# A change to a kernel

A Trainium2 kernel in raw Bass for eight cores. Each change is traced through the code before it is run; then its result is given, and at the end why.

## The inputs

From the reference program:

~~~python
kernel_name = 'mk_macaron_d1_jaxref_1024_b3c9ea'
~~~

The reference program's inputs, by name, type and shape, before any split over the cores:

~~~text
L0_attn_x: float32 [8, 2048, 1024]
L0_attn_w_qkv: float32 [3072, 1024]
L0_attn_b_qkv: float32 [3072]
L0_attn_w_out: float32 [1024, 1024]
L0_attn_b_out: float32 [1024]
L0_ffn_wqkv: float32 [2, 1024, 1536]
L0_ffn_q_scale: float32 [2, 64]
L0_ffn_k_scale: float32 [2, 64]
L0_ffn_wo: float32 [2, 512, 1024]
L0_ffn_ln_g: float32 [2, 1024]
L0_ffn_ln_b: float32 [2, 1024]
L0_ffn_w1: float32 [2, 1024, 5460]
L0_ffn_b1: float32 [2, 5460]
L0_ffn_w2: float32 [2, 2730, 1024]
L0_ffn_b2: float32 [2, 1024]
~~~

## The kernel

This version passes the check below. Parts that the changes do not touch are left out, as marked.

~~~python
import numpy as np
import ml_dtypes
from contextlib import ExitStack
import concourse.bass as bass
import concourse.mybir as mybir
from concourse.bass_utils import run_bass_kernel_spmd
F32 = mybir.dt.float32
BF16 = mybir.dt.bfloat16
AF = mybir.ActivationFunctionType
ALU = mybir.AluOpType
AX = mybir.AxisListType
BF = ml_dtypes.bfloat16
T = 2048
D = 1024
NT = 16
NF = 8
# ... lines 17 to 19 left out
HID = 2730
NH = 22
# ... lines 22 to 24 left out
ST_LN0 = 0
ST_RES = 5
ST_LIN = 6
ST_LN2 = 7
ST_FIN = 12
def st_attn(cl):
    return (1 if cl < 2 else 4) + 2 * cl
def st_mlp(cl):
    return st_attn(cl) + 1
def rot_tables():
# ... lines 35 to 41 left out
    scale = base[None, :] ** power[:, None]
# ... lines 43 to 61 left out
def mask_t_lin():
    k = np.arange(128)[:, None]
    q = np.arange(128)[None, :]
# ... lines 65 to 70 stand in the diff
    def __init__(self, nc, base, tag):
        self.nc, self.off, self.tag = nc, base, tag
    def put(self, name, shape, dtype):
        size = int(np.prod(shape[1:])) * np.dtype(mybir.dt.np(dtype)).itemsize
        t = self.nc.alloc_sbuf_tensor_at(f"{self.tag}_{name}", list(shape), dtype, offset=self.off)
        self.off += (size + 31) & ~31
        return t
SEMS = """const cpp cmask b1z
# ... lines 79 to 85 stand in the diff
    def __init__(self):
        self.es = ExitStack()
# ... lines 88 to 97 left out
    def din(self, name, shape, dtype):
        return self.nc.dram_tensor(name, list(shape), dtype, kind="ExternalInput").ap()
    def declare(self):
# ... lines 101 to 112 left out
        self.fw1 = self.din("fw1", [2, 1024, 5460], F32)
        self.fb1 = self.din("fb1", [2, 5460], F32)
        self.fw2 = self.din("fw2", [2, 2730, 1024], F32)
        self.fb2 = self.din("fb2", [2, 1024], F32)
        self.c_ident = self.din("c_ident", [128, 128], BF16)
        self.c_identf = self.din("c_identf", [128, 128], F32)
        self.c_maskf = self.din("c_maskf", [128, 640], BF16)
        self.c_maskl = self.din("c_maskl", [128, 128], BF16)
# ... lines 121 to 126 stand in the diff
        base = (nc.sbuf_base + 31) & ~31
        p = Region(nc, base, "c")
        self.X = p.put("X", [128, NT * D], F32)
        self.ident = p.put("ident", [128, 128], BF16)
        self.identf = p.put("identf", [128, 128], F32)
        self.maskf = p.put("maskf", [128, 640], BF16)
        self.maskl = p.put("maskl", [128, 128], BF16)
        self.onesb = p.put("onesb", [1, 128], BF16)
        self.lg_pp = p.put("lg", [128, 16], F32)
# ... lines 136 to 142 stand in the diff
        self.eps5, self.nhalf, self.tiny = (self.cc[:, i:i + 1] for i in range(3))
# ... lines 144 to 149 stand in the diff
        self.cs = a.put("cs", [128, NT * 64], BF16)
        self.cq = a.put("cq", [128, 4, NT * 64], BF16)
        self.qsb = a.put("qsb", [128, 4, 64], BF16)
        self.qsrow = a.put("qsrow", [1, 128], BF16)
        self.xs = a.put("xs", [128, 2, NF, 129], BF16)
        self.cast = a.put("cast", [128, 2, D], BF16)
# ... lines 156 to 163 left out
        self.c1 = a.put("c1", [128, 2, 512], F32)
        self.c2 = a.put("c2", [128, 2, 512], F32)
# ... lines 166 to 184 stand in the diff
        self.S = q.put("S", [128, 2, 520], F32)
        self.Sb = q.put("Sb", [128, 2, 520], BF16)
# ... lines 187 to 190 left out
        self.ln1 = q.put("ln1", [128, NF, QN * 128], BF16)
        self.lncast = q.put("lncast", [128, 2, D], BF16)
        self.wst = q.put("wst", [128, 1024], BF16)
        self.wt = q.put("wt", [128, NF, 512], BF16)
# ... lines 195 to 203 left out
        for r in (n, a, m, q):
            if r.off > nc.sbuf_top:
                raise MemoryError(f"{r.tag} ends at {r.off}")
        self.PT = es.enter_context(nc.psum_tensor("PT", [128, 1024], BF16))
        self.PS = es.enter_context(nc.psum_tensor("PS", [128, 3584], F32))
        bank = [self.PS[:, 512 * i:512 * (i + 1)] for i in range(7)]
# ... lines 210 to 224 stand in the diff
    def xt(self, t):
        return self.X[:, t * D:(t + 1) * D]
    def sp(self, e):
        s = self.sems
        e.dma_start(out=self.ident[:], in_=self.c_ident).then_inc(s["cmask"], 16)
# ... lines 230 to 236 stand in the diff
        for cl in range(4):
            if cl == 2:
# ... lines 239 to 242 left out
            self.wait_stage(e, st_attn(cl))
            for i in range(4):
# ... lines 245 to 256 stand in the diff
        for t in range(NT):
            if t >= 3:
                e.wait_ge(s["fin"], n * NT + t - 2)
            e.dma_start(out=self.xio[:, t % 3, :], in_=src[t * 128:(t + 1) * 128, :]).then_inc(s[f"xio{t % 3}"], 16)
# ... lines 261 to 263 left out
    def pool(self, e):
        nc, s = self.nc, self.sems
        e.wait_ge(s["b1z"], 2)
        with nc.allow_non_contiguous_dma("small"):
# ... lines 268 to 279 stand in the diff
            self.pool_attn(e, cl)
            self.pool_mlp(e, cl)
    def pool_attn(self, e, cl):
        s, l = self.sems, cl % 2
        self.wait_stage(e, st_attn(cl))
        for f in range(NF):
# ... lines 286 to 288 left out
        e.dma_start(out=self.qsrow[:, 0:64], in_=self.fqs[l].unsqueeze(0)).then_inc(s["qsr"], 16)
        e.dma_start(out=self.qsrow[:, 64:128], in_=self.fks[l].unsqueeze(0)).then_inc(s["qsr"], 16)
        for t in range(NT):
            g = cl * NT + t
            for qi in range(2):
# ... lines 294 to 297 left out
                c1v = self.c1[:, qi, :].rearrange("p (h u) -> p h u", u=64)
                tc = self.cq[:, 2 * qi, t * 64:(t + 1) * 64].unsqueeze(1).broadcast_to([128, 8, 64])
# ... lines 300 to 332 stand in the diff
        e.dma_start(out=self.abrow[:], in_=self.ab_qkv.unsqueeze(0)).then_inc(s["abr"], 16)
        e.dma_start(out=self.aorow[:], in_=self.ab_out.unsqueeze(0)).then_inc(s["aor"], 16)
        for qr in range(4):
# ... lines 336 to 340 left out
            for i in range(NF):
                w = qr * NF + i
# ... lines 343 to 345 left out
    def pe(self, e):
        s = self.sems
        e.wait_ge(s["cmask"], 64)
        e.wait_ge(s["const"], 1)
        for cl in range(4):
# ... lines 351 to 354 left out
    def pe_attn(self, e, cl):
        s = self.sems
        PT, ident = self.PT, self.ident
# ... lines 358 to 361 left out
        for t in range(NT):
# ... lines 363 to 372 left out
            else:
                e.wait_ge(s["res"], 2 * g)
            for gi, (reg, done) in enumerate(((self.pq, "q"), (self.pk, "k"), (self.pv, "v"))):
                for fc in range(NF):
                    off = 1 if fc < 4 else 0
# ... lines 378 to 407 left out
            for c in range(4):
                i = e.transpose(PT[:, c * 128:(c + 1) * 128], self.otm[:, ts, c * 128:(c + 1) * 128], ident[:])
# ... lines 410 to 413 left out
            for oh, reg in enumerate((self.pq, self.pk)):
                for c in range(4):
                    i = e.matmul(reg, self.ofm[:, ts, c * 128:(c + 1) * 128], self.wo[:, c, oh * 512:(oh + 1) * 512],
# ... lines 417 to 473 stand in the diff
        e.wait_ge(s["abr"], 16)
        e.wait_ge(s["aor"], 16)
        for qr in range(4):
            for tt in range(QN):
                n = qr * QN + tt
                e.wait_ge(s["lnout"], NT + n + 1)
                if tt:
                    e.wait_ge(s["ln1"], n)
                for fc in range(NF):
                    i = e.transpose(PT[:, fc * 128:(fc + 1) * 128], self.lncast[:, tt % 2, fc * 128:(fc + 1) * 128], ident[:])
# ... lines 484 to 515 left out
            for tt in range(QN):
                tg, ts = qr * QN + tt, tt % 2
                if tt == 0:
                    e.wait_ge(s["l_wo"], (qr + 1) * NF)
# ... lines 520 to 550 left out
                for oh in range(2):
                    for fc in range(NF):
                        e.matmul(self.ds[oh], self.lofm[:, fc * 128:(fc + 1) * 128], self.woT[:, fc, oh * 512:(oh + 1) * 512],
                                 start=(fc == 0), stop=False)
                    e.matmul(self.ds[oh], self.onesb[:], self.aorow[0:1, oh * 512:(oh + 1) * 512],
                             start=False, stop=True).then_inc(s["l_out"], 1)
    def dve(self, e):
        s = self.sems
        self.nch = 0
        e.memset(self.b1a_pp[:], 0.0).then_inc(s["b1z"], 1)
        e.memset(self.b1g_pp[:], 0.0).then_inc(s["b1z"], 1)
        e.memset(self.eps5, 1e-5)
        e.memset(self.nhalf, -0.5)
# ... lines 564 to 573 stand in the diff
                self.dve_lin(e)
                for t in range(NT):
# ... lines 576 to 580 left out
    def chain(self, e, ins):
        self.nch += 1
        ins.then_inc(self.sems["vch"], 1)
        e.wait_ge(self.sems["vch"], self.nch)
# ... lines 585 to 587 left out
    def dve_ln(self, e, n, src, dst):
        s = self.sems
        sc, qc, nm, rs = self.ln_cols(n)
        e.wait_ge(s["lnsq"], n + 1)
        e.reduce_sum(qc, self.scr[:], axis=AX.X).then_inc(s["lnred"], 1)
        self.chain(e, e.reduce_sum(sc, src, axis=AX.X))
        self.chain(e, e.tensor_scalar(nm, sc, -1.0 / D, None, ALU.mult))
        self.chain(e, e.tensor_mul(rs, nm, nm))
        e.scalar_tensor_tensor(qc, qc, 1.0 / D, rs, ALU.mult, ALU.subtract).then_inc(s["lnvar"], 1)
        e.wait_ge(s["lnrs"], n + 1)
        i = e.tensor_scalar(dst, src, nm, rs, ALU.add, ALU.mult)
        i.then_inc(s["lnout"], 1)
        return i
    def dve_res(self, e, n):
        s = self.sems
# ... lines 603 to 606 left out
    def dve_attn(self, e, cl):
        s = self.sems
        PT = self.PT
# ... lines 610 to 618 left out
        for i4 in range(4):
            e.wait_ge(s["cst"], 16 * (cl * 4 + i4 + 1))
# ... lines 621 to 623 left out
            e.tensor_tensor(ov, tv, qv, ALU.mult).then_inc(s["mkt"], 1)
# ... lines 625 to 627 left out
        for t in range(NT):
# ... lines 629 to 647 left out
            for qi, reg in enumerate((self.pq, self.pk)):
                if g:
                    e.wait_ge(s["c1"], 2 * g - 1 + qi)
                e.tensor_tensor(self.qn[:, qi, :].rearrange("p (h u) -> p h u", u=64),
                                reg.rearrange("p (h u) -> p h u", u=64),
                                rss[:, qi * 8:qi * 8 + 8].unsqueeze(2).broadcast_to([128, 8, 64]), ALU.mult).then_inc(s["qn"], 1)
            for qi in range(2):
# ... lines 655 to 660 left out
                e.tensor_tensor(c2v[:, :, 32:64], qnv[:, :, 0:32], ts1, ALU.mult).then_inc(s["c2"], 1)
            for qi, (dst, tr, done) in enumerate(((self.qf[:, ts, :], "qT", "qf"), (self.kf[:, t % 6, :], "kT", "kf"))):
# ... lines 663 to 666 left out
                e.tensor_copy(dst, PT[:, qi * 512:(qi + 1) * 512]).then_inc(s[done], 1)
            for h in range(FH):
# ... lines 669 to 671 left out
                e.reduce_max(self.stat[:, acol:acol + 1], self.sreg[h % 2][:, 0:m * 128], axis=AX.X, negate=True).then_inc(s["mx"], 1)
                e.wait_ge(s["pT"], hh + 1)
                e.tensor_tensor(self.at[:, h % 2, 0:m * 128], PT[:, 0:m * 128], self.maskf[:, (5 - m) * 128:640],
                                ALU.mult).then_inc(s["at"], 1)
# ... lines 676 to 678 left out
            e.tensor_copy(self.ofm[:, ts, :], PT[:, 0:512]).then_inc(s["ofm"], 1)
            for oh, reg in enumerate((self.pq, self.pk)):
                e.wait_ge(s["wo_mm"], 2 * g + oh + 1)
                xo = self.X[:, t * D + oh * 512:t * D + (oh + 1) * 512]
# ... lines 683 to 752 stand in the diff
        e.memset(self.S[:, 1, :], 0.0)
        e.memset(self.Sb[:, 1, :], 0.0).then_inc(s["l_Sb"], 1)
        for i4 in range(QN):
            e.memset(self.v1l[:, i4, :].rearrange("p (h u) -> p h u", u=65)[:, :, 64:65], 1.0)
        for qr in range(4):
            for tt in range(QN):
# ... lines 759 to 761 left out
                e.tensor_copy(self.ln1[:, :, tt * 128:(tt + 1) * 128],
                              PT[:].rearrange("p (cc u) -> p cc u", u=128)).then_inc(s["ln1"], 1)
            for og in range(6):
                for i4 in range(4):
# ... lines 766 to 769 left out
                    e.tensor_copy(self.wt[:, :, i4 * 128:(i4 + 1) * 128],
                                  PT[:].rearrange("p (cc u) -> p cc u", u=128)).then_inc(s["lw"], 1)
                for tt in range(QN):
# ... lines 773 to 775 left out
                    if og < 4:
# ... lines 777 to 779 left out
                        dst = self.qtm if og < 2 else self.ktm
                        e.scalar_tensor_tensor(dst[:, tt, (og % 2) * 512:(og % 2) * 512 + 512], ps, 0.0, self.eexp[:],
                                               ALU.max, ALU.add).then_inc(s["l_qk"], 1)
# ... lines 783 to 786 left out
            for i8 in range(NF):
                e.wait_ge(s["l_woT"], qr * NF + i8 + 1)
                e.tensor_copy(self.woT[:, :, i8 * 128:(i8 + 1) * 128],
                              PT[:].rearrange("p (cc u) -> p cc u", u=128)).then_inc(s["l_wo"], 1)
            for tt in range(QN):
                tg, ts = qr * QN + tt, tt % 2
                e.wait_ge(s["lqT"], tg + 1)
                e.tensor_copy(self.lqf[:, ts, :], PT[:]).then_inc(s["lqf"], 1)
                e.wait_ge(s["lkT"], tg + 1)
                e.tensor_copy(self.lkf[:, ts, :], PT[:]).then_inc(s["lkf"], 1)
                So, Sn = (tg + 1) % 2, tg % 2
                for h in range(LH):
                    hh, nq = tg * LH + h, h % 2
                    e.wait_ge(s["l_at"], hh + 1)
                    e.tensor_tensor(self.lat[:, h % 3, :], self.atr[h % 3], self.maskl[:], ALU.mult).then_inc(s["l_atm"], 1)
                    e.wait_ge(s["l_av"], hh + 1)
                    e.tensor_scalar(self.nrc[:, nq * 2:nq * 2 + 1], self.lav[nq][:, 64:65], 1e-6, None, ALU.add).then_inc(s["l_nr"], 1)
# ... lines 804 to 806 left out
                for hf in range(2):
                    e.tensor_tensor(self.S[:, Sn, hf * 260:hf * 260 + 260], self.ds[hf][:, 0:260],
                                    self.S[:, So, hf * 260:hf * 260 + 260], ALU.add).then_inc(s["l_S"], 1)
# ... lines 810 to 814 left out
                e.tensor_copy(self.lofm[:], PT[:]).then_inc(s["l_ofm"], 1)
                for oh in range(2):
                    e.wait_ge(s["l_out"], 2 * tg + oh + 1)
                    xo = self.X[:, tg * D + oh * 512:tg * D + (oh + 1) * 512]
                    i = e.tensor_tensor(xo, self.ds[oh], xo, ALU.add)
                    i.then_inc(s["l_res"], 1)
    def act(self, e):
        s = self.sems
# ... lines 823 to 825 left out
        for cl in range(4):
# ... lines 827 to 832 left out
    def act_ln(self, e, n, src, ready):
        s = self.sems
        sc, qc, nm, rs = self.ln_cols(n)
# ... lines 836 to 838 left out
        e.activation(self.scr[:], src, AF.Square).then_inc(s["lnsq"], 1)
        e.wait_ge(s["lnvar"], n + 1)
        e.activation(sc, qc, AF.Ln, bias=self.eps5).then_inc(s["lnln"], 1)
        e.wait_ge(s["lnln"], n + 1)
        e.activation(rs, sc, AF.Exp, scale=self.nhalf).then_inc(s["lnrs"], 1)
    def act_attn(self, e, cl):
        s = self.sems
        self.wait_stage(e, st_attn(cl))
        for t in range(NT):
# ... lines 848 to 855 left out
            e.activation(rss[:, 16:32], rss[:, 0:16], AF.Ln, bias=self.tiny).then_inc(s["rln"], 1)
            e.wait_ge(s["rln"], g + 1)
            e.activation(rss[:, 0:16], rss[:, 16:32], AF.Exp, scale=self.nhalf).then_inc(s["rn"], 1)
            for h in range(FH):
# ... lines 860 to 862 left out
                e.activation(self.ex[:, h % 2, 0:m * 128], self.sreg[h % 2][:, 0:m * 128], AF.Exp,
                             bias=self.stat[:, acol:acol + 1]).then_inc(s["ex"], 1)
                e.wait_ge(s["rc"], hh + 1)
                e.activation(self.otm[:, ts, h * 64:(h + 1) * 64], self.avr[h % 2][:, 0:64], AF.Copy,
# ... lines 867 to 897 stand in the diff
        for qr in range(4):
            for tt in range(QN):
                self.act_ln(e, NT + qr * QN + tt, self.xt(qr * QN + tt), self.stage_end(ST_LIN))
            for k in range(qr * 16, qr * 16 + 16):
                e.wait_ge(s["l_emin"], k + 1)
                e.activation(self.eexp[:], self.emin[:], AF.Exp).then_inc(s["l_eexp"], 1)
            for tg in range(qr * QN, qr * QN + QN):
                for h in range(LH):
                    hh, nq = tg * LH + h, h % 2
                    e.wait_ge(s["l_rc"], hh + 1)
                    e.activation(self.lotm[:, h * 64:(h + 1) * 64], self.lav[nq][:, 0:64], AF.Copy,
                                 scale=self.nrc[:, nq * 2 + 1:nq * 2 + 2]).then_inc(s["l_otm"], 1)
# ... lines 910 to 914 left out
def kernel(L0_attn_x, L0_attn_w_qkv, L0_attn_b_qkv, L0_attn_w_out, L0_attn_b_out,
# ... lines 916 to 946 left out
    res = run_bass_kernel_spmd(mk.nc, in_maps, core_ids=list(range(8)))
    return np.stack([res.results[c]["y"] for c in range(8)], axis=0)
~~~

## The check

Each version is built for the chip and then run in the instruction-level simulator with its race detector on. The run must end, and the outputs must be finite and agree with the reference within bounds. A version can fail by a data race, a semaphore race, a deadlock, NaN or inf, wrong values, a read of memory that it has not written, or a refusal by the build. The simulator fills memory that was never written with NaN and refuses most reads of bytes that still belong to an earlier tile. The race detector takes semaphore waits and drains, with what follows from them, as order. Queue order serves between TensorE's matmuls and transposes, except in the row-tile case below; on another engine it does not order a compute instruction's write after an earlier compute instruction's read, whatever the distance. It also counts as data races, when nothing orders them, two engines on one PSUM bank and 32-partition quadrant, reads included; two matmuls from different row tiles of one tiling mode into one bank and quadrant; and two Pool instructions in which different Q7 cores both read or both write the same 16 partitions, the cores being counted from each operand's start partition. A wait on an engine's compute instruction covers its earlier compute instructions. Most reads of SBUF or PSUM bytes last written under another tensor's name are refused, padding included.

## Change 1, to the kernel above

~~~diff
--- before.py
+++ after.py
@@ -65,6 +65,12 @@
     return (k <= q).astype(np.float32).astype(BF)
 def wj_of(j):
     return min(128, HID - 128 * j)
+W1B = 4
+UNITS = [(j, 0) for j in range(3)] + [(j, 1) for j in range(3)] + [(j, th) for j in range(3, NH) for th in range(2)]
+NU = len(UNITS)
+LN_TILE = {1: (2, 0), 2: (2, 2), 4: (3, 0), 5: (3, 2)}
+def unit_end(nw):
+    return nw // NH * NU + UNITS.index((nw % NH, 1)) + 1
 def ktiles(t):
     return list(range(max(0, t - 4), t + 1))
 class Region:
@@ -79,7 +85,7 @@
 xio0 xio1 xio2 lnsq lnred lnvar lnln lnrs lnout spill yout
 wqkv wo qsr cst qsp qscp mkt cast xs_T xs q k v sq ssq rln rn qn c1 c2 qpb qT qf kT kf
 sc mx ex pT at av rc otm oT ofm wo_mm res
-m_sq m_sum sh m_cm m_ln m_rs m_mr mrsh nrm nT ln2 w1_0 w1_1 pa pg abf gelu h2 w2 w2mm w2t tb m_res bnd
+m_st m_sh m_var m_ln m_rs nrmA nrmB nT ln2d ln2a bnd w1_0 w1_1 w1_2 w1_3 w2 mm1 gelu h2 mm2 m_res b2in b2hi b2lo b2out
 abr aor l_sz lT ln1 lw_T lw l_p l_emin l_eexp l_qk wst l_woT l_wo l_wst2 lqT lqf lkT lkf l_at l_atm l_av l_nr l_rc l_otm l_ds l_S l_Sb l_oT l_ofm l_out l_res
 vch x1in fin""".split()
 class MK:
@@ -121,6 +127,7 @@
         self.c_tabs = [self.din(n, [128, NT * 64], BF16) for n in ("c_csq", "c_sxq", "c_csk", "c_sxk")]
         self.y = nc.dram_tensor("y", [T, D], F32, kind="ExternalOutput").ap()
         self.x2_spill = nc.dram_tensor("x2spill", [T, D], F32, kind="Internal").ap()
+        self.b2hl = nc.dram_tensor("b2hl", [2, 2, D], BF16, kind="Internal").ap()
         self.sems = {n: self.es.enter_context(nc.semaphore("s_" + n)) for n in SEMS}
     def place(self):
         nc, es = self.nc, self.es
@@ -136,7 +143,6 @@
         self.lb_pp = p.put("lb", [128, 16], F32)
         self.b1a_pp = p.put("b1a", [128, 2 * NH], F32)
         self.b1g_pp = p.put("b1g", [128, 2 * NH], F32)
-        self.b2_pp = p.put("b2", [128, 16], F32)
         self.stat = p.put("stat", [128, 128], F32)
         self.scr = p.put("scr", [128, 1024], F32)
         self.cc = p.put("cc", [128, 4], F32)
@@ -144,6 +150,8 @@
         work = p.off
         n = Region(nc, work, "n")
         self.xio = n.put("xio", [128, 3, D], F32)
+        self.b2f = n.put("b2f", [2, D], F32)
+        self.b2h = n.put("b2h", [2, 2, D], BF16)
         a = Region(nc, work, "a")
         self.wqkv = a.put("wqkv", [128, NF, 1536], BF16)
         self.wo = a.put("wo", [128, 4, 1024], BF16)
@@ -166,19 +174,18 @@
         self.rn = a.put("rn", [128, 4, 32], F32)
         self.qpb = a.put("qpb", [128, 2, 512], BF16)
         m = Region(nc, work, "m")
-        self.st2 = m.put("st2", [128, 64], F32)
-        self.sh2 = m.put("sh2", [128, 32], F32)
-        self.cm = m.put("cm", [128, 32], F32)
-        self.mr = m.put("mr", [128, 64], F32)
-        self.nrm = m.put("nrm", [128, 2, D], BF16)
+        self.Q = m.put("Q", [128, 4, NT, 2], F32)
+        self.bst = m.put("bst", [128, 2, 12], F32)
+        self.mu = m.put("mu", [128, 4, 8], F32)
+        self.rs = m.put("rs", [128, 4, 8], F32)
+        self.dif = m.put("dif", [128, 4, 8], F32)
+        self.nrm = m.put("nrm", [128, 4, D], BF16)
         self.ln2 = m.put("ln2", [128, NF, 1025], BF16)
         self.bnd = m.put("bnd", [128, NF, 1], BF16)
         self.h2 = m.put("h2", [128, NH, 1024], BF16)
-        self.w1b = m.put("w1b", [128, 2, NF, 256], BF16)
-        self.abf = m.put("abf", [128, 2, 512], BF16)
-        self.gbf = m.put("gbf", [128, 2, 512], BF16)
-        self.wof = m.put("wof", [128, NH, 128], BF16)
-        self.w2t = m.put("w2t", [128, 1024], F32)
+        self.w2b = m.put("w2b", [128, NH, 1024], BF16)
+        self.w1b = m.put("w1b", [128, W1B, NF, 256], BF16)
+        self.gbf = m.put("gbf", [128, 3, 512], BF16)
         q = Region(nc, work, "l")
         self.abrow = q.put("abrow", [1, 3072], BF16)
         self.aorow = q.put("aorow", [1, 1024], BF16)
@@ -210,15 +217,16 @@
         self.sreg = [self.PS[:, 0:640], self.PS[:, 1024:1664]]
         self.pq, self.pk, self.pv = bank[4], bank[5], bank[6]
         self.avr = [self.pv[:, 0:65], self.pq[:, 0:65]]
-        self.pa, self.pg = bank[0:2], bank[2:4]
+        self.pa, self.pg = bank[0:3], bank[3:6]
+        self.pt2 = [self.PT, bank[6].bitcast(BF16)]
         self.lp = bank[0:3]
         self.ds = bank[0:2]
         self.atr = [b[:, 0:128] for b in bank[2:5]]
         self.lav = [b[:, 0:65] for b in bank[5:7]]
     def stage_end(self, k):
-        return {ST_LN0 + 1: ("lnout", NT), 2: ("res", 32), 3: ("m_res", 128), 4: ("res", 64), ST_RES: ("m_res", 256),
+        return {ST_LN0 + 1: ("lnout", NT), 2: ("res", 32), 3: ("m_res", 32), 4: ("res", 64), ST_RES: ("m_res", 64),
                 ST_LIN: ("fin", NT), ST_LN2: ("l_res", 2 * NT), ST_LN2 + 1: ("lnout", 3 * NT), 9: ("res", 96),
-                10: ("m_res", 384), 11: ("res", 128), ST_FIN: ("m_res", 512)}[k]
+                10: ("m_res", 96), 11: ("res", 128), ST_FIN: ("m_res", 128)}[k]
     def wait_stage(self, e, k):
         name, count = self.stage_end(k)
         e.wait_ge(self.sems[name], count)
@@ -230,7 +238,13 @@
         e.dma_start(out=self.identf[:], in_=self.c_identf).then_inc(s["cmask"], 16)
         e.dma_start(out=self.maskf[:], in_=self.c_maskf).then_inc(s["cmask"], 16)
         e.dma_start(out=self.maskl[:], in_=self.c_maskl).then_inc(s["cmask"], 16)
+        e.dma_start(out=self.b2f[:], in_=self.fb2).then_inc(s["b2in"], 16)
         for t in range(NT):
+            if t == 4:
+                e.wait_ge(s["b2hi"], 1)
+                e.wait_ge(s["b2lo"], 1)
+                for k in range(2):
+                    e.dma_start(out=self.b2hl[:, k, :], in_=self.b2h[:, k, :]).then_inc(s["b2out"], 16)
             if t >= 3:
                 e.wait_ge(s["lnout"], t - 2)
             e.dma_start(out=self.xio[:, t % 3, :], in_=self.x_in[t * 128:(t + 1) * 128, :]).then_inc(s[f"xio{t % 3}"], 16)
@@ -245,12 +259,24 @@
                 if cl * 4 + i:
                     e.wait_ge(s["mkt"], cl * 4 + i)
                 e.dma_start(out=self.cs[:], in_=self.c_tabs[i]).then_inc(s["cst"], 16)
+            self.sp_mlp(e, cl)
         e.wait_ge(s["spill"], 16 * NT)
         self.sp_reload(e, 1, self.x2_spill)
         for t in range(NT):
             e.wait_ge(s["fin"], NT + t + 1)
             e.dma_start(out=self.y[t * 128:(t + 1) * 128, :], in_=self.xt(t)).then_inc(s["yout"], 16)
         e.wait_ge(s["yout"], 16 * NT)
+    def sp_mlp(self, e, cl):
+        s, Q = self.sems, self.Q
+        for b in range(4):
+            t0, t1 = 4 * b, 4 * b + 4
+            e.wait_ge(s["m_st"], cl * (NT + 1) + 1 + min(t1 + 1, NT))
+            e.dma_start(out=Q[0:127, 1, t0:t1, :], in_=Q[1:128, 0, t0:t1, :]).then_inc(s["m_sh"], 16)
+            up = min(t1, NT - 1)
+            e.dma_start(out=Q[127:128, 1, t0:up, :], in_=Q[0:1, 0, t0 + 1:up + 1, :]).then_inc(s["m_sh"], 16)
+            e.dma_start(out=Q[1:128, 2, t0:t1, :], in_=Q[0:127, 3, t0:t1, :]).then_inc(s["m_sh"], 16)
+            dn = max(t0, 1)
+            e.dma_start(out=Q[0:1, 2, dn:t1, :], in_=Q[127:128, 3, dn - 1:t1 - 1, :]).then_inc(s["m_sh"], 16)
     def sp_reload(self, e, n, src):
         s = self.sems
         self.wait_stage(e, ST_FIN if n else ST_RES)
@@ -268,12 +294,12 @@
             for l in range(2):
                 for dst, src in ((self.lg_pp[:, l * 8:(l + 1) * 8], self.flng[l].rearrange("(c p) -> p c", p=128)),
                                  (self.lb_pp[:, l * 8:(l + 1) * 8], self.flnb[l].rearrange("(c p) -> p c", p=128)),
-                                 (self.b2_pp[:, l * 8:(l + 1) * 8], self.fb2[l].rearrange("(c p) -> p c", p=128)),
                                  (self.b1a_pp[:, l * NH:l * NH + 21], self.fb1[l, 0:2688].rearrange("(c p) -> p c", p=128)),
                                  (self.b1a_pp[0:42, l * NH + 21:l * NH + 22], self.fb1[l, 2688:2730].unsqueeze(1)),
                                  (self.b1g_pp[:, l * NH:l * NH + 21], self.fb1[l, 2730:5418].rearrange("(c p) -> p c", p=128)),
-                                 (self.b1g_pp[0:42, l * NH + 21:l * NH + 22], self.fb1[l, 5418:5460].unsqueeze(1))):
+                                 (self.b1g_pp[64:106, l * NH + 21:l * NH + 22], self.fb1[l, 5418:5460].unsqueeze(1))):
                     e.dma_start(out=dst, in_=src, allow_slow_non_contiguous=True).then_inc(s["cpp"], 16)
+        e.wait_ge(s["b2out"], 32)
         for cl in range(4):
             if cl == 2:
                 self.pool_lin(e)
@@ -300,33 +326,43 @@
                 e.tensor_tensor(c1v, qnv, tc, ALU.mult).then_inc(s["c1"], 1)
     def pool_mlp(self, e, cl):
         s, l = self.sems, cl % 2
-        for c in range(4):
-            if c == 0:
-                e.wait_ge(s["m_sum"], NT * (cl + 1))
-            src = (self.st2[0:127, 32:48], self.st2[0:127, 48:64], self.st2[127:128, 32:47], self.st2[127:128, 48:63])[c]
-            dst = (self.sh2[1:128, 0:16], self.sh2[1:128, 16:32], self.sh2[0:1, 1:16], self.sh2[0:1, 17:32])[c]
-            e.dma_start(out=dst, in_=src).then_inc(s["sh"], 16)
-        e.wait_ge(s["m_rs"], cl + 1)
-        e.dma_start(out=self.mr[0:127, 32:64], in_=self.mr[1:128, 0:32]).then_inc(s["mrsh"], 16)
-        e.dma_start(out=self.mr[127:128, 32:47], in_=self.mr[0:1, 1:16]).then_inc(s["mrsh"], 16)
-        e.dma_start(out=self.mr[127:128, 48:63], in_=self.mr[0:1, 17:32]).then_inc(s["mrsh"], 16)
-        for g in range(2):
-            cg = cl * 2 + g
-            for j in range(NH):
-                wj, n = wj_of(j), cg * NH + j
-                if j >= 2:
-                    e.wait_ge(s["pg"], 2 * (n - 1))
-                e.dma_start(out=self.w1b[:, j % 2, :, 0:wj],
-                            in_=self.fw1[l, :, 128 * j:128 * j + wj].rearrange("(a p) h -> p a h", p=128)).then_inc(s[f"w1_{j % 2}"], 16)
-                e.dma_start(out=self.w1b[:, j % 2, :, 128:128 + wj],
-                            in_=self.fw1[l, :, HID + 128 * j:HID + 128 * j + wj].rearrange("(a p) h -> p a h", p=128)).then_inc(s[f"w1_{j % 2}"], 16)
-            for of in range(8):
-                n = cg * 8 + of
-                if n:
-                    e.wait_ge(s["w2mm"], 2 * n)
-                e.dma_start(out=self.wof[:, 0:21, :],
-                            in_=self.fw2[l, 0:2688, of * 128:(of + 1) * 128].rearrange("(j p) o -> p j o", p=128)).then_inc(s["w2"], 16)
-                e.dma_start(out=self.wof[0:42, 21, :], in_=self.fw2[l, 2688:HID, of * 128:(of + 1) * 128]).then_inc(s["w2"], 16)
+        self.wait_stage(e, st_mlp(cl))
+        nw = self.pool_w1(e, cl, 0, W1B)
+        for b in range(2):
+            self.pool_nrm(e, cl, b)
+        for j in range(NH):
+            nw = self.pool_w1(e, cl, nw, W1B + j + 1)
+            wj = wj_of(j)
+            e.dma_start(out=self.w2b[0:wj, j, :], in_=self.fw2[l, 128 * j:128 * j + wj, :]).then_inc(s["w2"], 16)
+        e.dma_start(out=self.w2b[42:44, NH - 1, :], in_=self.b2hl[l]).then_inc(s["w2"], 16)
+        nw = self.pool_w1(e, cl, nw, NH + W1B)
+        self.pool_nrm(e, cl, 2)
+        self.pool_nrm(e, cl, 3)
+        self.pool_w1(e, cl, nw, 2 * NH)
+    def pool_w1(self, e, cl, nw, upto):
+        s, l = self.sems, cl % 2
+        w1v = self.fw1[l].rearrange("(a p) (two h) -> p a two h", p=128, two=2)
+        while nw < upto:
+            j, slot = nw % NH, nw % W1B
+            wj = wj_of(j)
+            if nw >= W1B:
+                e.wait_ge(s["mm1"], cl * 2 * NU + unit_end(nw - W1B))
+            dst = self.w1b[:, slot, :, 0:256 if wj == 128 else 128].rearrange("p a (two h) -> p a two h", two=2)
+            for k in range(2):
+                e.dma_start(out=dst[:, :, k, 0:wj], in_=w1v[:, :, k, 128 * j:128 * j + wj]).then_inc(s[f"w1_{slot}"], 16)
+            nw += 1
+        return nw
+    def pool_nrm(self, e, cl, b):
+        s = self.sems
+        n = cl * 4 + b
+        e.wait_ge(s["m_rs"], n + 1)
+        if b:
+            e.wait_ge(s["nT"], 4 * n)
+        for i4 in range(4):
+            t = 4 * b + i4
+            i = e.tensor_scalar(self.nrm[:, i4, 512:1024], self.X[:, t * D + 512:(t + 1) * D],
+                                self.mu[:, b, 4 + i4:5 + i4], self.rs[:, b, 4 + i4:5 + i4], ALU.subtract, ALU.mult)
+        i.then_inc(s["nrmB"], 1)
     def pool_lin(self, e):
         s = self.sems
         self.wait_stage(e, ST_LIN)
@@ -417,57 +453,81 @@
                                  start=(c == 0), stop=(c == 3))
                 i.then_inc(s["wo_mm"], 1)
     def pe_mlp(self, e, cl):
-        s, PT, ident = self.sems, self.PT, self.ident
+        s = self.sems
+        for k in range(4):
+            self.pe_lnpair(e, cl, 0, k)
         for g in range(2):
             cg = cl * 2 + g
+            for u, (j, th) in enumerate(UNITS):
+                if g == 0 and u == 3:
+                    self.pe_lnpair(e, cl, 1, 3)
+                wj, r = wj_of(j), g * (NU + 8) + u
+                nw = g * NH + j
+                e.wait_ge(s[f"w1_{nw % W1B}"], 32 * self.w1_loads(cl, nw))
+                if u >= 3:
+                    e.wait_ge(s["h2"], cg * NU + u - 2)
+                elif g:
+                    e.wait_ge(s["m_res"], 2 * (cg * 8 - 2 + u))
+                if g == 0 and th == 0:
+                    self.wait_ln2(e, cl, 0)
+                elif th and u <= 3:
+                    self.wait_ln2(e, cl, 2 * g + 1)
+                elif g:
+                    self.wait_ln2(e, cl, 2)
+                w = self.w1b[:, nw % W1B, :, :]
+                if wj == 128:
+                    self.pe_w1(e, self.pa[r % 3], w[:, :, 0:128], th)
+                    self.pe_w1(e, self.pg[r % 3], w[:, :, 128:256], th).then_inc(s["mm1"], 1)
+                else:
+                    self.pe_w1(e, self.pa[r % 3][0:64 + wj, :], w[:, :, 0:64 + wj], th).then_inc(s["mm1"], 1)
+                if g == 0 and u < 3:
+                    self.pe_lnpair(e, cl, 1, u)
             for tt in range(8):
-                n = cg * 8 + tt
-                e.wait_ge(s["nrm"], n + 1)
-                if tt or g:
-                    e.wait_ge(s["ln2"], n)
-                for fc in range(NF):
-                    i = e.transpose(PT[:, fc * 128:(fc + 1) * 128], self.nrm[:, tt % 2, fc * 128:(fc + 1) * 128], ident[:])
-                i.then_inc(s["nT"], 1)
-            e.wait_ge(s["ln2"], (cg + 1) * 8)
-            for j in range(NH):
-                wj, n = wj_of(j), cg * NH + j
-                e.wait_ge(s[f"w1_{j % 2}"], 32 * (cg * 11 + j // 2 + 1))
-                for th in range(2):
-                    if j:
-                        e.wait_ge(s["abf"], 2 * n - 1 + th)
-                    elif g:
-                        e.wait_ge(s["m_res"], 64 * cg)
-                    for fc in range(NF):
-                        off = (1 if fc < 4 else 0) + th * 512
-                        i = e.matmul(self.pa[th][0:wj, :], self.w1b[:, j % 2, fc, 0:wj], self.ln2[:, fc, off:off + 512],
-                                     start=(fc == 0), stop=(fc == NF - 1))
-                    i.then_inc(s["pa"], 1)
-                    if j:
-                        e.wait_ge(s["gelu"], 2 * n - 1 + th)
-                    for fc in range(NF):
-                        off = (1 if fc < 4 else 0) + th * 512
-                        i = e.matmul(self.pg[th][0:wj, :], self.w1b[:, j % 2, fc, 128:128 + wj], self.ln2[:, fc, off:off + 512],
-                                     start=(fc == 0), stop=(fc == NF - 1))
-                    i.then_inc(s["pg"], 1)
-            e.wait_ge(s["h2"], 2 * NH * (cg + 1))
-            for of in range(8):
-                n = cg * 8 + of
-                e.wait_ge(s["w2"], 32 * (n + 1))
-                for th in range(2):
-                    if of:
-                        e.wait_ge(s["w2t"], 2 * n - 1 + th)
-                    for j in range(NH):
-                        wj = wj_of(j)
-                        i = e.matmul(self.pa[th], self.wof[0:wj, j, :], self.h2[0:wj, j, th * 512:(th + 1) * 512],
+                r = g * (NU + 8) + NU + tt
+                if tt < 3:
+                    e.wait_ge(s["h2"], cg * NU + NU - 2 + tt)
+                else:
+                    e.wait_ge(s["m_res"], 2 * (cg * 8 + tt - 2))
+                if tt == 0:
+                    e.wait_ge(s["w2"], 16 * (NH + 1) * (cl + 1))
+                for j in range(NH):
+                    kj = 128 if j < NH - 1 else wj_of(j) + 2
+                    if tt == 0 and j == NH - 1:
+                        e.wait_ge(s["h2"], (cg + 1) * NU)
+                    for oh, reg in enumerate((self.pa[r % 3], self.pg[r % 3])):
+                        i = e.matmul(reg, self.h2[0:kj, j, tt * 128:(tt + 1) * 128], self.w2b[0:kj, j, oh * 512:(oh + 1) * 512],
                                      start=(j == 0), stop=(j == NH - 1))
-                    i.then_inc(s["w2mm"], 1)
-                for tt in range(8):
-                    k = n * 8 + tt
-                    if tt % 4 == 0:
-                        e.wait_ge(s["w2t"], 2 * n + tt // 4 + 1)
-                    if of or tt >= 2:
-                        e.wait_ge(s["m_res"], k - 1)
-                    e.transpose(self.pg[tt % 2][:, 0:128], self.w2t[:, tt * 128:(tt + 1) * 128], self.identf[:]).then_inc(s["tb"], 1)
+                i.then_inc(s["mm2"], 1)
+                if g == 0 and tt in LN_TILE:
+                    b, k = LN_TILE[tt]
+                    self.pe_lnpair(e, cl, b, k)
+                    self.pe_lnpair(e, cl, b, k + 1)
+    def pe_w1(self, e, reg, w, th):
+        for fc in range(NF):
+            off = (1 if fc < 4 else 0) + th * 512
+            i = e.matmul(reg, w[:, fc, :], self.ln2[:, fc, off:off + 512], start=(fc == 0), stop=(fc == NF - 1))
+        return i
+    def w1_loads(self, cl, nw):
+        return cl * len(range(nw % W1B, 2 * NH, W1B)) + nw // W1B + 1
+    def wait_ln2(self, e, cl, b):
+        s = self.sems
+        n = 2 * (cl * 4 + b + 1)
+        e.wait_ge(s["ln2d"], n)
+        e.wait_ge(s["ln2a"], n)
+    def pe_lnpair(self, e, cl, b, k):
+        s = self.sems
+        n = cl * 4 + b
+        if k == 0:
+            e.wait_ge(s["nrmA"], n + 1)
+            e.wait_ge(s["nrmB"], n + 1)
+        if 4 * n + k >= 2:
+            e.wait_ge(s[("ln2d", "ln2a")[k % 2]], 2 * n + k // 2)
+        for f2 in range(2):
+            for i4 in range(4):
+                fc = 2 * k + f2
+                i = e.transpose(self.pt2[k % 2][:, (f2 * 4 + i4) * 128:(f2 * 4 + i4 + 1) * 128],
+                                self.nrm[:, i4, fc * 128:(fc + 1) * 128], self.ident[:])
+        i.then_inc(s["nT"], 1)
     def pe_lin(self, e):
         s, PT, ident = self.sems, self.PT, self.ident
         self.wait_stage(e, ST_LIN)
@@ -564,10 +624,14 @@
         e.memset(self.tiny, 1e-24)
         e.memset(self.onesb[:], 1.0).then_inc(s["const"], 1)
         e.wait_ge(s["cmask"], 64)
+        e.wait_ge(s["b2in"], 16)
+        e.tensor_copy(self.b2h[:, 0, :], self.b2f[:]).then_inc(s["b2hi"], 1)
+        e.wait_ge(s["b2hi"], 1)
+        e.tensor_tensor(self.b2h[:, 1, :], self.b2f[:], self.b2h[:, 0, :], ALU.subtract).then_inc(s["b2lo"], 1)
         for t in range(NT):
             e.wait_ge(s[f"xio{t % 3}"], self.xio_count(0, t))
             i = self.dve_ln(e, t, self.xio[:, t % 3, :], self.xt(t))
-        e.wait_ge(s["cpp"], 16 * 14)
+        e.wait_ge(s["cpp"], 16 * 12)
         for cl in range(4):
             if cl == 2:
                 self.dve_res(e, 0)
@@ -683,70 +747,98 @@
                 i = e.tensor_tensor(xo, reg, xo, ALU.add)
                 i.then_inc(s["res"], 1)
     def dve_mlp(self, e, cl):
-        s, l, PT = self.sems, cl % 2, self.PT
-        st2, sh2, cm, mr = self.st2, self.sh2, self.cm, self.mr
+        s, l = self.sems, cl % 2
         self.wait_stage(e, st_mlp(cl))
-        e.memset(mr[:], 0.0)
-        e.memset(sh2[0:1, :], 0.0)
-        for t in range(NT):
-            e.reduce_sum(st2[:, t:t + 1], self.X[:, t * D:t * D + 512], axis=AX.X)
-            e.wait_ge(s["m_sq"], 2 * (cl * NT + t + 1))
-            e.reduce_sum(st2[:, 32 + t:33 + t], self.X[:, t * D + 512:(t + 1) * D], axis=AX.X).then_inc(s["m_sum"], 1)
-        e.wait_ge(s["sh"], 64 * (cl + 1))
-        e.wait_ge(s["m_sum"], NT * (cl + 1))
-        self.chain(e, e.tensor_add(cm[:], st2[:, 0:32], sh2[:]))
-        self.chain(e, e.tensor_scalar(mr[:, 0:16], cm[:, 0:16], -1.0 / D, None, ALU.mult))
-        self.chain(e, e.tensor_mul(mr[:, 16:32], mr[:, 0:16], mr[:, 0:16]))
-        e.scalar_tensor_tensor(mr[:, 32:48], cm[:, 16:32], 1.0 / D, mr[:, 16:32], ALU.mult, ALU.subtract).then_inc(s["m_cm"], 1)
-        e.wait_ge(s["mrsh"], 48 * (cl + 1))
+        e.memset(self.h2[32:64, NH - 1, :], 1.0)
+        e.memset(self.ln2[:, :, 0:1], 0.0)
+        e.memset(self.Q[:], 0.0).then_inc(s["m_st"], 1)
+        e.wait_ge(s["m_st"], cl * (NT + 1) + 1)
+        for t in range(5):
+            self.dve_stat(e, cl, t)
+        self.dve_block(e, cl, 0)
+        self.dve_nrm(e, cl, 0)
+        for k in (0, 2):
+            self.dve_lnpair(e, cl, 0, k)
+        for t in range(5, 9):
+            self.dve_stat(e, cl, t)
+        self.dve_block(e, cl, 1)
+        self.dve_nrm(e, cl, 1)
         for g in range(2):
             cg = cl * 2 + g
+            for u, (j, th) in enumerate(UNITS):
+                if g == 0 and u in (1, 3):
+                    self.dve_lnpair(e, cl, 1, u - 1)
+                if g == 0 and u == 6:
+                    self.wait_ln2(e, cl, 1)
+                    e.tensor_copy(self.bnd[:], self.ln2[:, :, 1024:1025]).then_inc(s["bnd"], 1)
+                if g == 0 and 8 <= u < 15:
+                    self.dve_stat(e, cl, u + 1)
+                if g == 0 and u in (20, 22):
+                    self.dve_block(e, cl, u // 2 - 8)
+                wj, r, n = wj_of(j), g * (NU + 8) + u, cg * NU + u
+                e.wait_ge(s["gelu"], n + 1)
+                e.scalar_tensor_tensor(self.h2[0:wj, j, th * 512:(th + 1) * 512], self.pa[r % 3][0:wj, :],
+                                       self.b1a_pp[0:wj, l * NH + j:l * NH + j + 1], self.gbf[0:wj, u % 3, :],
+                                       ALU.add, ALU.mult).then_inc(s["h2"], 1)
             if g == 0:
-                e.memset(self.ln2[:, :, 0:1], 0.0)
-            else:
                 e.wait_ge(s["bnd"], cl + 1)
-                e.wait_ge(s["pg"], 2 * NH * cg)
+                e.wait_ge(s["mm1"], (cg + 1) * NU)
                 e.tensor_copy(self.ln2[:, :, 0:1], self.bnd[:])
             for tt in range(8):
-                t, n = 8 * g + tt, cg * 8 + tt
-                if n >= 2:
-                    e.wait_ge(s["nT"], n - 1)
-                e.tensor_scalar(self.nrm[:, tt % 2, 0:512], self.X[:, t * D:t * D + 512],
-                                mr[:, t:t + 1], mr[:, 16 + t:17 + t], ALU.add, ALU.mult)
-                e.tensor_scalar(self.nrm[:, tt % 2, 512:1024], self.X[:, t * D + 512:(t + 1) * D],
-                                mr[:, 32 + t:33 + t], mr[:, 48 + t:49 + t], ALU.add, ALU.mult).then_inc(s["nrm"], 1)
-                e.wait_ge(s["nT"], n + 1)
-                for fc in range(NF):
-                    lc = l * 8 + fc
-                    i = e.tensor_scalar(self.ln2[:, fc, 1 + tt * 128:1 + (tt + 1) * 128], PT[:, fc * 128:(fc + 1) * 128],
-                                        self.lg_pp[:, lc:lc + 1], self.lb_pp[:, lc:lc + 1], ALU.mult, ALU.add)
-                i.then_inc(s["ln2"], 1)
-            if g == 0:
-                e.wait_ge(s["ln2"], (cg + 1) * 8)
-                e.tensor_copy(self.bnd[:], self.ln2[:, :, 1024:1025]).then_inc(s["bnd"], 1)
-            for j in range(NH):
-                for th in range(2):
-                    n = (cg * NH + j) * 2 + th
-                    e.wait_ge(s["pa"], n + 1)
-                    e.tensor_scalar(self.abf[:, th, :], self.pa[th], self.b1a_pp[:, l * NH + j:l * NH + j + 1], None,
-                                    ALU.add).then_inc(s["abf"], 1)
-                    e.wait_ge(s["gelu"], n + 1)
-                    e.wait_ge(s["abf"], n + 1)
-                    e.tensor_mul(self.h2[:, j, th * 512:(th + 1) * 512], self.abf[:, th, :], self.gbf[:, th, :]).then_inc(s["h2"], 1)
-            for of in range(8):
-                n = cg * 8 + of
-                for th in range(2):
-                    e.wait_ge(s["w2mm"], 2 * n + th + 1)
-                    if n:
-                        e.wait_ge(s["tb"], 8 * n)
-                    e.tensor_scalar(self.w2t[:, th * 512:(th + 1) * 512], self.pa[th],
-                                    self.b2_pp[:, l * 8 + of:l * 8 + of + 1], None, ALU.add).then_inc(s["w2t"], 1)
-                for tt in range(8):
-                    t = 8 * g + tt
-                    e.wait_ge(s["tb"], n * 8 + tt + 1)
-                    xo = self.X[:, t * D + of * 128:t * D + (of + 1) * 128]
-                    i = e.tensor_tensor(xo, self.pg[tt % 2][:, 0:128], xo, ALU.add)
-                    i.then_inc(s["m_res"], 1)
+                t, r = 8 * g + tt, g * (NU + 8) + NU + tt
+                e.wait_ge(s["mm2"], cg * 8 + tt + 1)
+                for oh, reg in enumerate((self.pa[r % 3], self.pg[r % 3])):
+                    xo = self.X[:, t * D + oh * 512:t * D + (oh + 1) * 512]
+                    e.tensor_tensor(xo, reg, xo, ALU.add).then_inc(s["m_res"], 1)
+                if g == 0 and tt == 0:
+                    self.dve_nrm(e, cl, 2)
+                if g == 0 and tt in LN_TILE:
+                    self.dve_lnpair(e, cl, *LN_TILE[tt])
+                if g == 0 and tt == 2:
+                    self.dve_nrm(e, cl, 3)
+    def dve_stat(self, e, cl, t):
+        s = self.sems
+        st = self.bst[:, t % 2, :]
+        if t >= 2:
+            e.wait_ge(s["m_st"], cl * (NT + 1) + t)
+        e.bn_stats(st[:, 0:6], self.X[:, t * D:t * D + 512])
+        self.chain(e, e.bn_stats(st[:, 6:12], self.X[:, t * D + 512:(t + 1) * D]))
+        e.bn_aggr(self.Q[:, 0, t, :], st[:, 0:6])
+        e.bn_aggr(self.Q[:, 3, t, :], st[:, 6:12]).then_inc(s["m_st"], 1)
+    def dve_block(self, e, cl, b):
+        s = self.sems
+        t0 = 4 * b
+        e.wait_ge(s["m_sh"], 64 * (cl * 4 + b + 1))
+        e.wait_ge(s["m_st"], cl * (NT + 1) + 1 + min(t0 + 5, NT))
+        A, B = self.Q[:, 0:2, t0:t0 + 4, :], self.Q[:, 2:4, t0:t0 + 4, :]
+        two = lambda a: a.rearrange("p (v i) -> p v i", i=4)
+        mu, rs, d = two(self.mu[:, b, :]), two(self.rs[:, b, :]), two(self.dif[:, b, :])
+        e.tensor_tensor(mu, A[:, :, :, 0], B[:, :, :, 0], ALU.add)
+        e.tensor_tensor(d, A[:, :, :, 0], B[:, :, :, 0], ALU.subtract)
+        self.chain(e, e.tensor_tensor(rs, A[:, :, :, 1], B[:, :, :, 1], ALU.add))
+        e.tensor_scalar(mu, mu, 0.5, None, ALU.mult)
+        self.chain(e, e.tensor_tensor(d, d, d, ALU.mult))
+        self.chain(e, e.tensor_scalar(d, d, 0.25, None, ALU.mult))
+        e.scalar_tensor_tensor(rs, rs, 0.5, d, ALU.mult, ALU.add).then_inc(s["m_var"], 1)
+    def dve_nrm(self, e, cl, b):
+        s = self.sems
+        n = cl * 4 + b
+        e.wait_ge(s["m_rs"], n + 1)
+        if b:
+            e.wait_ge(s["nT"], 4 * n)
+        for i4 in range(4):
+            t = 4 * b + i4
+            i = e.tensor_scalar(self.nrm[:, i4, 0:512], self.X[:, t * D:t * D + 512],
+                                self.mu[:, b, i4:i4 + 1], self.rs[:, b, i4:i4 + 1], ALU.subtract, ALU.mult)
+        i.then_inc(s["nrmA"], 1)
+    def dve_lnpair(self, e, cl, b, k):
+        s, l = self.sems, cl % 2
+        e.wait_ge(s["nT"], (cl * 4 + b) * 4 + k + 1)
+        for f2 in range(2):
+            fc = 2 * k + f2
+            i = e.tensor_scalar(self.ln2[:, fc, 1 + b % 2 * 512:513 + b % 2 * 512], self.pt2[k % 2][:, f2 * 512:(f2 + 1) * 512],
+                                self.lg_pp[:, l * 8 + fc:l * 8 + fc + 1], self.lb_pp[:, l * 8 + fc:l * 8 + fc + 1], ALU.mult, ALU.add)
+        i.then_inc(s["ln2d"], 1)
     def dve_lin(self, e):
         s, PT = self.sems, self.PT
         self.wait_stage(e, ST_LIN)
@@ -867,31 +959,45 @@
                              scale=self.stat[:, acol + 1:acol + 2]).then_inc(s["otm"], 1)
     def act_mlp(self, e, cl):
         s, l = self.sems, cl % 2
-        st2, mr = self.st2, self.mr
         self.wait_stage(e, st_mlp(cl))
-        for t in range(NT):
-            n = 2 * (cl * NT + t)
-            if n:
-                e.wait_ge(s["m_sq"], n - 1)
-            e.activation(self.scr[:, 0:512], self.X[:, t * D:t * D + 512], AF.Square,
-                         accum_out=st2[:, 16 + t:17 + t]).then_inc(s["m_sq"], 1)
-            if n:
-                e.wait_ge(s["m_sq"], n)
-            e.activation(self.scr[:, 512:1024], self.X[:, t * D + 512:(t + 1) * D], AF.Square,
-                         accum_out=st2[:, 48 + t:49 + t]).then_inc(s["m_sq"], 1)
-        e.wait_ge(s["m_cm"], cl + 1)
-        e.activation(mr[:, 48:64], mr[:, 32:48], AF.Ln, bias=self.eps5).then_inc(s["m_ln"], 1)
-        e.wait_ge(s["m_ln"], cl + 1)
-        e.activation(mr[:, 16:32], mr[:, 48:64], AF.Exp, scale=self.nhalf).then_inc(s["m_rs"], 1)
-        for cg in (2 * cl, 2 * cl + 1):
-            for j in range(NH):
-                for th in range(2):
-                    n = (cg * NH + j) * 2 + th
-                    e.wait_ge(s["pg"], n + 1)
-                    if n >= 2:
-                        e.wait_ge(s["h2"], n - 1)
-                    e.activation(self.gbf[:, th, :], self.pg[th], AF.Gelu,
-                                 bias=self.b1g_pp[:, l * NH + j:l * NH + j + 1]).then_inc(s["gelu"], 1)
+        self.act_rs(e, cl, 0)
+        for k in (1, 3):
+            self.act_lnpair(e, cl, 0, k)
+        self.act_rs(e, cl, 1)
+        for g in range(2):
+            cg = cl * 2 + g
+            for u, (j, th) in enumerate(UNITS):
+                if g == 0 and u in (2, 3):
+                    self.act_lnpair(e, cl, 1, 2 * u - 3)
+                wj, r, n = wj_of(j), g * (NU + 8) + u, cg * NU + u
+                e.wait_ge(s["mm1"], n + 1)
+                if n >= 3:
+                    e.wait_ge(s["h2"], n - 2)
+                if wj == 128:
+                    src, bias = self.pg[r % 3], self.b1g_pp[:, l * NH + j:l * NH + j + 1]
+                else:
+                    src, bias = self.pa[r % 3][64:64 + wj, :], self.b1g_pp[64:64 + wj, l * NH + j:l * NH + j + 1]
+                e.activation(self.gbf[0:wj, u % 3, :], src, AF.Gelu, bias=bias).then_inc(s["gelu"], 1)
+            if g == 0:
+                self.act_rs(e, cl, 2)
+                self.act_rs(e, cl, 3)
+                for b, k in LN_TILE.values():
+                    self.act_lnpair(e, cl, b, k + 1)
+    def act_rs(self, e, cl, b):
+        s = self.sems
+        n = cl * 4 + b + 1
+        e.wait_ge(s["m_var"], n)
+        e.activation(self.dif[:, b, :], self.rs[:, b, :], AF.Ln, bias=self.eps5).then_inc(s["m_ln"], 1)
+        e.wait_ge(s["m_ln"], n)
+        e.activation(self.rs[:, b, :], self.dif[:, b, :], AF.Exp, scale=self.nhalf).then_inc(s["m_rs"], 1)
+    def act_lnpair(self, e, cl, b, k):
+        s, l = self.sems, cl % 2
+        e.wait_ge(s["nT"], (cl * 4 + b) * 4 + k + 1)
+        for f2 in range(2):
+            fc = 2 * k + f2
+            i = e.activation(self.ln2[:, fc, 1 + b % 2 * 512:513 + b % 2 * 512], self.pt2[k % 2][:, f2 * 512:(f2 + 1) * 512],
+                             AF.Identity, bias=self.lb_pp[:, l * 8 + fc:l * 8 + fc + 1], scale=self.lg_pp[:, l * 8 + fc:l * 8 + fc + 1])
+        i.then_inc(s["ln2a"], 1)
     def act_lin(self, e):
         s = self.sems
         self.wait_stage(e, ST_LIN)
~~~

### Trace

1. Hunks in order.
- Helpers: `W1B = 4`, 44 `UNITS`, `LN_TILE`, `unit_end`.
- Semaphores: new `m_st`, `m_sh`, `m_var`, `nrmA/B`, `ln2d/a`, `w1_2`, `w1_3`, `mm1`, `mm2`, `b2*`.
- DRAM `b2hl`; `b2_pp` removed; `b2f`, `b2h` added after `xio`.
- Region m: `Q`, `bst`, `mu`, `rs`, `dif`, 4-slot `nrm`, `w2b`, 4-slot `w1b`, 3-slot `gbf`.
- PSUM: `pa` banks 0-2, `pg` banks 3-5, `pt2` = PT and bank 6. `m_res` stage ends are 32 per class.
- SP: b2 round trip, and `sp_mlp` with four shift DMAs per block on `m_sh`.
- Pool: w1/w2 loads and half of `nrm`. PE, DVE and ACT: MLP rewritten.

2. Space. The printed p buffers: 65536 + 256 + 512 + 1280 + 256 + 256 + 64 + 64 + 192 + 192 + 512 + 4096 + 32 = 73248. Region m: 512 + 96 + 384 + 8192 + 16416 + 32 + 45056 + 45056 + 16384 + 3072 = 135200. The sum is 208448 bytes plus `sbuf_base`, against about 208 KiB = 212992 usable in the Trainium skill's SBUF page. That leaves 4544 bytes for the base, whose value is not printed. It fits for a small base.

3. b2 path. SP loads `b2f`, DVE writes hi, waits `b2hi`, writes lo. SP waits both at t = 4 and stores two DMAs; Pool waits `b2out` 32 before class 0. Does attention overwrite `b2h` early? `b2f/b2h` lie at 12288..20480 of the work area, inside `wqkv` (24576 bytes). The printed Pool wait precedes the attention code on Pool; the `wqkv` load itself is in left-out lines. `cpp` now has 6 × 2 DMAs and DVE waits 16 × 12, which agrees.

4. w1 slots. Two DMAs per load give 32; `w1_loads` gives 11 loads per slot per class. A reload of slot nw waits `mm1` for `unit_end(nw - 4)`, and PE had waited for the earlier load before that unit. So no two loads of one slot are in flight together. For j = 21 the slot has columns 0:42 and 64:106; columns 42:64 hold finite values of an earlier load under the same name, and their PSUM rows are not read.

5. Last hidden tile and b2. `h2[32:64, 21]` is set to 1.0, then rows 0:42 are overwritten after the `m_st` wait, leaving rows 42 and 43 at one. `w2b[42:44, 21]` gets hi and lo; K = 42 + 2 = 44 reads exactly the written rows. `w2` reaches 16 × 23 per class, and PE waits only for the total.

6. PSUM rotation. Unit u ≥ 3 waits `h2` u - 2, so unit u - 3 is finished. At g = 1, r = 52 + u; its predecessor r - 3 is residual tile 5 + u, and `2 * (cg * 8 - 2 + u)` counts through it. mm2 tile 0 waits `h2` 42, covering unit 41, the predecessor; tile 3 waits two `m_res` of tile 0. These banks close. ACT's Gelu source at partitions 64:106 finishes before DVE reads the same bank at 0:42, by `gelu`.

7. `gbf` slot at the g boundary. Unit 42 of g = 0 uses slot 0, and so does unit 0 of g = 1, n = 44, which waits only `h2` ≥ 42. Is the read by unit 42 unordered? ACT also waits `mm1` 45, which PE reaches only after an `m_res` that DVE posts after all its h2 work. It is ordered.

8. LN pairs. PE pair 4n + k waits count `2 * n + k // 2` on the engine that evacuates the same `pt2`, hence pair k - 2. The ln2 columns rewritten by block 2 are read by g = 0 units, and evacuation waits `nT`, behind those matmuls on PE. The `ln2` column 0 write waits `bnd` and all `mm1` of g = 0, and precedes `ln2d` of block 2. These close.

9. Statistics. `dve_stat` t waits `m_st` cl·17 + t, so the `bst` slot of t - 2 is free; the chain orders both `bn_stats` before `bn_aggr`. SP block b needs stat t1, and its threshold 1 + min(t1 + 1, 16) counts it: 6, 10, 14, 17 for class 0.

10. `m_sh` counting. Each SP block issues four DMAs, 64 in all, on the one semaphore; DVE waits `64 * (cl * 4 + b + 1)`. Can a later block add to the count before an earlier one is complete?
- Block 0: SP starts at `m_st` 6. DVE runs stats 0..4, then `dve_block(0)` waits 64. Stats 5..8 follow that wait, so `m_st` 10, and with it SP's block 1, comes after block 0 landed.
- Block 1: `dve_block(1)` waits 128 before the units loop. Stats 9..15 run at u = 8..14, after it. So block 2 starts after block 1 landed.
- Block 2: SP's threshold 14 is met by stat 12 at u = 11. Block 3: threshold 17 is met by stat 15 at u = 14. `dve_block(2)` waits 192 only at `u in (20, 22)`, u = 20, after both thresholds.

So nothing between block 2's issue and block 3's issue waits on `m_sh`. SP merely goes from `wait_ge(m_st, 14)` to `wait_ge(m_st, 17)`, and those increments come from DVE stats that do not depend on the shift DMAs.

11. Could queue order on SP make it safe? All eight DMAs are SP-issued. The Trainium skill's DMA page says completion is not FIFO per issuing engine, and that two DMAs in flight sharing one semaphore can meet a wait through the later one's early increments. It also says that on HWDGE the sequencer immediately writes the 16 - k increments of unused engines. The one-partition DMAs of block 3, such as `Q[127:128, 1, 12:15, :]`, can therefore help reach 192 while a block 2 DMA has not landed. `dve_block(2)` then reads `Q[:, 1:3, 8:12]` without order. The first wait of this kind is class 0, g = 0, u = 20, on every schedule: the fault is in the order relation, not in luck.

12. Remaining places. `dve_block(3)` waits 256, the total so far; the next class's first shift waits for new stats, so that wait is sound. Pool order does not deadlock: w1 load 25 waits `mm1` 44, reached before PE's `w2` wait; `pool_nrm(2)` follows and PE needs it only at tile 1. ACT's `act_rs(2)` follows all g = 0 units and DVE's `dve_nrm(2)` follows tile 0, with no cycle. `Q[127, 1, 15]` and `Q[0, 2, 0]` stay at the memset zero.

13. Weighing. The uncertain items are the unseen base in step 2 and left-out lines. The one definite fault is the `m_sh` wait at 192, which increments of block 3 can meet in place of block 2's. The unordered read of `Q` follows from the same wait, but the wait itself is the ambiguous point. The forecast is a semaphore race, met in the first class's MLP.

Verdict before the run: it fails with a semaphore race (chance of passing: 8 in 100).

### Result

The version failed with a semaphore race.

~~~text
SemaphoreRace: DVE (I-29119) waits for semaphore $153 s_m_sh >= 192, which can be met by SP (I-172) (incremented it to 144), SP (I-173) (incremented it to 160), SP (I-174) (incremented it to 176), SP (I-175) (incremented it to 192) and also by SP (I-177) (incremented it to 208), SP (I-178) (incremented it to 224), SP (I-179) (incremented it to 240), SP (I-180) (incremented it to 256): on hardware the wait may pass after either.
~~~

## Trying a fix

Steps 10 and 11 found this: `s_m_sh >= 192` is the wait of `dve_block(2)`, I-172 to I-175 are block 2's shift DMAs, and I-177 to I-180 are block 3's. SP must see block 2's count before issuing block 3; `sp_mlp` can do so for every block.

~~~diff
--- before.py
+++ after.py
@@ -271,4 +271,6 @@
         for b in range(4):
             t0, t1 = 4 * b, 4 * b + 4
+            if cl * 4 + b:
+                e.wait_ge(s["m_sh"], 64 * (cl * 4 + b))
             e.wait_ge(s["m_st"], cl * (NT + 1) + 1 + min(t1 + 1, NT))
             e.dma_start(out=Q[0:127, 1, t0:t1, :], in_=Q[1:128, 0, t0:t1, :]).then_inc(s["m_sh"], 16)
~~~

Before block 3 of class 0, SP waits for 192, exactly the twelve earlier DMAs at 16 each. Block 3's increments then follow those the DVE wait counts. The new wait depends only on DMAs already issued, so it adds no cycle, and it takes no space. What remains is a later fault in the rewritten MLP that this message hid, in a count or in left-out lines; no such fault was found in the printed ones. Chance of passing: 82 in 100.

The patched version passed the check.

The pass confirms that the reported race is gone and that no other fault stops the check; the patched version was not run on a chip. The patch cures the fault and gives up the overlap of the shift DMAs of blocks 2 and 3. "SP must see block 2's count before issuing block 3" is too strong: a semaphore per block would also do. The printed code shows no other place to mend.

## Why change 1 failed

The rule is in the Trainium skill's DMA page: completion is not FIFO per issuing engine, and of two DMAs in flight on one semaphore the later one's early increments can satisfy a wait meant for the earlier. Before the change, `sh` took one group of four DMAs per class, and DVE waited for all of it before the next class.

A chip could be harmed too: the increments of engines that a DMA does not use are posted at once, so `dve_block` could read `Q[:, 1:3, 8:12]` before the shifts land.

The trace in hindsight. Step 10 decided it, with step 11 supplying the completion rule; both hold, and the thresholds 6, 10, 14, 17 recount correctly. In step 2, "about 208 KiB = 212992 usable" serves only as an estimate, since the code's limit is the unprinted `nc.sbuf_top`; its buffer sums recount to 73248 and 135200. Step 2 rested on a base whose value is not printed, and step 3 on the unseen `wqkv` load. The patched version, which changes neither, settles that the space fits and that the check accepts the b2 path, the PSUM rotation and the LN pairs.

To carry over. When blocks of DMAs share one semaphore and a consumer waits for the count of an earlier block, check that the next block's increments are ordered after that wait or after the increments it counts; otherwise make the issuing engine wait for that count, or give each block in flight its own semaphore.
